# A change to a kernel

A Trainium2 kernel in raw Bass. Each change is traced through the code before it is run; then its result is given, and at the end why.

## The inputs

The reference program's inputs, by name, type and shape:

~~~text
x: float32 [8, 512, 2048]
ctx_4096: float32 [8, 512, 2048]
L0_ffn_W: float32 [2048, 2048]
L0_ffn_bias: float32 [2048]
L0_ffn_A: float32 [16, 16, 2048]
L0_ffn_Bf: float32 [16, 2048, 16]
L0_ffn_coeffs: float32 [16]
L0_ffn_scales: float32 [16]
~~~

## The kernel

This version passes the check below. Parts that the changes do not touch are left out, as marked.

~~~python
from contextlib import ExitStack
import numpy as np
import concourse.bass as bass
from concourse import mybir
F32 = mybir.dt.float32
F16 = mybir.dt.float16
I32 = mybir.dt.int32
ALU = mybir.AluOpType
ACT = mybir.ActivationFunctionType
AX = mybir.AxisListType
T = 128
BATCH, L, D = 8, 512, 2048
TB = L // T
WC = 512
CH = 256
CHUNKS = D // CH
N = BATCH * CHUNKS
SUB = CH // T
XB, VB, LB = 3, 2, 5
LAG, KQ, WR = 14, 4, 3
UNFOLD_FROM = 8
PW, PREPARED = 4, 8
TOPK = int(2 * np.log(L))
KEPT2 = TOPK - 8
NEG = -3.0e38
EPS = 1e-5
ROWS = BATCH * L
TILES = ROWS // T
OT = D // T
DB = D // T
EXPERTS, RANK = 16, 16
ER = EXPERTS * RANK // T
W_SCALE = 2.0 ** 14
H_SCALE = 2.0 ** 10
LAG_SCALE = 2.0 ** 12
EXP_BITS = 0x7F800000
INV_BITS = 0x7F000000
ROOT_BITS = 0x5F3759DF
LINKS, TILE_LINKS, ROOT_LINKS = 12, 9, 14
def position_order():
    p = np.arange(T)
    return np.concatenate([p, 2 * T - 1 - p, 2 * T + p, L - 1 - p])
def lag_order():
    n = np.arange(1, T)
    return np.concatenate([[T], n, [0], 2 * T - n])
# ... lines 46 to 77 left out
def lags_of(weights):
    return weights.rearrange("p (h a l) -> p h a l", h=2, a=2)
def at_least(engine, sem, value):
    if isinstance(value, int) and value <= 0:
        return
    engine.wait_ge(sem, value)
def wait_apart(nc, engine, sem, value, cell):
    at_least(engine, sem, value)
    nc.vector.memset(cell, 0.0)
# ... lines 87 to 120 left out
class Shared:
    def __init__(self, nc, ctx, x, values, consts):
        sb = lambda name, shape, dt=F32: ctx.enter_context(nc.sbuf_tensor(name, shape, dt))
        sem = lambda name: ctx.enter_context(nc.semaphore(name))
# ... lines 125 to 139 left out
    def load_x(self, sp, n):
        sp.dma_start(self.xs[n % XB][:, :, :], chunk_of(self.x, n)).then_inc(self.x_in[n % XB], 16)
    def load_v(self, sp, n):
        sp.dma_start(self.vs[n % VB][:, :, :], chunk_of(self.values, n)).then_inc(self.v_in[n % VB], 16)
        sp.dma_start(self.last[n % LB][:, :], last_row_of(self.values, n).partition_broadcast(T)
                     ).then_inc(self.last_in[n % LB], 16)
    def load_fold(self, sp):
        sp.dma_start(self.fold[:], self.consts["fold"]).then_inc(self.const_in[0], 16)
    def load_matrices(self, sp):
        for name, dst in (("inv", self.inv), ("lags", self.lags), ("ident16", self.ident16), ("out", self.outm)):
            sp.dma_start(dst[:], self.consts[name]).then_inc(self.const_in[1], 16)
def columns_of(n):
    return slice((n % CHUNKS) * CH, (n % CHUNKS + 1) * CH)
def chunk_of(dram, n):
    return dram[n // CHUNKS, :, columns_of(n)].rearrange("(k p) d -> p k d", p=T)
def parts_of(dram, n):
    return dram[n // CHUNKS, :, :, columns_of(n)].rearrange("k p d -> p k d")
def last_row_of(dram, n):
    return dram[n // CHUNKS, 3 * T, columns_of(n)]
def flow(nc, shared, x, W, A, Bf, coeffs, scales, parts, x1s, hrow, bias, whi, wlo, wscale, out):
# ... lines 160 to 162 left out
    part_rows = parts.rearrange("b k p d -> (b k p) d")
    windows = CHUNKS * (BATCH - 1) + LAG + CHUNKS
    with ExitStack() as ctx:
        sb = lambda name, shape, dt=F32: ctx.enter_context(nc.sbuf_tensor(name, shape, dt))
        sem = lambda name: ctx.enter_context(nc.semaphore(name))
# ... lines 168 to 175 left out
        with ExitStack() as early:
            pre = lambda name, shape, dt=F32: early.enter_context(nc.sbuf_tensor(name, shape, dt))
# ... lines 178 to 185 left out
        attn = sb("f_attn", [T, D])
# ... lines 187 to 200 left out
        rows = [sb(f"a_rows{i}", [T, D]) for i in range(2)]
# ... lines 202 to 236 left out
        ps = ctx.enter_context(nc.psum_tensor("a_ps", [T, 4, 2, CH], F32))
        f_ps = ctx.enter_context(nc.psum_tensor("f_ps", [T, TB, WC], F32))
# ... lines 239 to 290 left out
        f_raised = sem("a_f_raised")
        parts_out = sem("a_parts_out")
        rows_in = [sem(f"a_rows_in{i}") for i in range(2)]
        rows_summed = sem("a_rows_summed")
# ... lines 295 to 306 left out
        b_weighted = sem("p_b_weighted")
        delta_mm = sem("p_delta_mm")
        pw_added = sem("p_w_added")
        pw_link = sem("p_link")
        pw_scale_known = sem("p_w_scale_known")
        pw_scaled = sem("p_w_scaled")
        p_hi_done = sem("p_hi_done")
        p_lo_done = sem("p_lo_done")
        pw_summed = sem("p_w_summed")
        p_hi_turned = sem("p_hi_turned")
        p_lo_turned = sem("p_lo_turned")
        p_hi_out = sem("p_hi_out")
        p_lo_out = sem("p_lo_out")
        scale_out = sem("p_scale_out")
        x_bn_done = sem("p_bn_done")
        x_mv_done = sem("p_mv_done")
        x_var_done = sem("p_var_done")
        x_link = sem("p_x_link")
        w_in = [sem(f"f_w_in{i}") for i in range(WR)]
        w_read = sem("f_w_read")
        h_in = [sem(f"f_h_in{i}") for i in range(4)]
        h_out = sem("f_h_out")
        x1_out = sem("f_x1_out")
        attn_in = sem("f_attn_in")
        row_added = sem("f_row_added")
        bn_done = sem("f_bn_done")
        mv_done = sem("f_mv_done")
        f_var_done = sem("f_var_done")
        f_link = sem("f_link")
        f_gain_done = sem("f_gain_done")
        f_shift_done = sem("f_shift_done")
        h_done = sem("f_h_done")
        hi_done = sem("f_hi_done")
        hi_copied = sem("f_hi_copied")
        lo_done = sem("f_lo_done")
        product_mm = sem("f_product_mm")
        y_done = sem("f_y_done")
        y_added = sem("f_y_added")
        x1p_in = sem("f_x1p_in")
        scale_in = sem("f_scale_in")
        bias_in = sem("f_bias_in")
        bias_added = sem("f_bias_added")
        out_out = sem("f_out_out")
        block = ctx.enter_context(nc.Block())
        def stats_tile(w):
            if 1 <= w <= 4:
                return w - 1
            if w >= 5 and (w - 5) % CHUNKS < 4 and (w - 5) // CHUNKS < BATCH - 2:
                return TB * ((w - 5) // CHUNKS + 1) + (w - 5) % CHUNKS
            return None
        def rows_job(w):
            return sum(stats_tile(i) is not None or row_tile(i) is not None for i in range(w % 2, w + 1, 2))
        def row_tile(w):
            if w >= 9 and (w - 9) % CHUNKS < 4 and (w - 9) // CHUNKS < BATCH:
                return TB * ((w - 9) // CHUNKS) + (w - 9) % CHUNKS
            return None
        def product_window(w):
            b, i = divmod(w - LAG, CHUNKS)
            return (b, i) if 0 <= b < BATCH else None
        def folded_once(n):
            return UNFOLD_FROM <= n < LAG
        def turned_by_dma(n):
            at = product_window(n)
            return n < N and at is not None
        def halved_odd(n):
            return turned_by_dma(n)
        def odd_joins(n):
            return SUB * sum(halved_odd(i) for i in range(n))
        def dma_turns(n):
            return sum(turned_by_dma(i) for i in range(n))
        def finished_group(w):
            at = product_window(w - 1)
            return 4 * at[0] + at[1] // 2 if at and at[1] % 2 else None
        @block.sync
        def _(sp):
            def load_x(n):
                if n < N:
                    at_least(sp, q_mm, 2 * (n - XB + 1))
                    shared.load_x(sp, n)
            def load_v(n):
                if n >= N:
                    return
                at_least(sp, v_mm, 2 * (n - VB + 1))
                at_least(sp, z_added, n - LB + 1)
                shared.load_v(sp, n)
            def load_rows(w):
                m, r = stats_tile(w), row_tile(w)
                if m is None and r is None:
                    return
                at_least(sp, rows_done, sum(stats_tile(i) is not None for i in range(w - 1)))
                at_least(sp, lo_done, sum(row_tile(i) is not None for i in range(w - 1)))
                at_least(sp, pw_summed, 2 * min(w - 2, PREPARED))
                source = r if m is None else m + TB
                sp.dma_start(rows[w % 2][:, :], x_rows[source * T:(source + 1) * T, :]).then_inc(rows_in[w % 2], 16)
            def load_attn(r, early):
                if r >= TILES:
                    return
                at_least(sp, row_added, r)
                if r == 0 and early:
                    sp.wait_ge(delta_mm, TB * OT)
                cols = slice(0, D) if r % TB else slice(0, D - CH) if early else slice(D - CH, D)
                sp.wait_ge(parts_out, 16 * (CHUNKS * (r // TB + 1) - (r % TB == 0 and early)))
                sp.dma_start(attn[:, cols], part_rows[r * T:(r + 1) * T, cols]).then_inc(attn_in, 16)
            def store_parts(n):
                sp.wait_ge(out_moved, n + 1)
                sp.dma_start(parts_of(parts, n), so[:, :, :]).then_inc(parts_out, 16)
            def turn_weights(n):
                at_least(sp, w0_mm, 2 * n)
                for part, written in enumerate((scaled, w_low)):
                    sp.wait_ge(written, SUB * (n + 1))
                    sp.dma_start_transpose(w_lag[:, part, :, :], w_row[:, part, :, :].rearrange("p g l -> p (g l)")
                                           ).then_inc(w_dma, 16)
            def store_x1(w, r):
                sp.wait_ge(row_added, r + 1)
                sp.dma_start(x1s[r * T:(r + 1) * T, :], rows[w % 2][:, :]).then_inc(x1_out, 16)
            def store_h(r):
                sp.wait_ge(hi_done, r + 1)
                sp.dma_start(hrow[0, r * T:(r + 1) * T, :], row_hi[:, :]).then_inc(h_out, 16)
                sp.wait_ge(lo_done, r + 1)
                sp.dma_start(hrow[1, r * T:(r + 1) * T, :], row_lo[:, :]).then_inc(h_out, 16)
            def unit_read(u):
                g, q = u // 4, u % 4
                if u < 0:
                    return
                if q == 3:
                    sp.wait_ge(product_mm, TB * (g + 1))
                else:
                    sp.wait_ge(w_read, 3 * g + q + 1)
            def load_weights(u):
                if u >= 16 * BATCH:
                    return
                unit_read(u - WR)
                o, q = u % 16 // 4, u % 4
                for dst, source in ((w_hi, whi), (w_lo, wlo)):
                    sp.dma_start(dst[u % WR][:, :, :, :].rearrange("p a k o -> p (a k o)"),
                                 source[:, o, q].rearrange("p a k o -> p (a k o)")).then_inc(w_in[u % WR], 16)
            def load_h(b, q):
                if b >= BATCH:
                    return
                unit_read(16 * (b - 1) + 12 + q)
                sp.wait_ge(h_out, 32 * TB * (b + 1))
                cols = slice(q * KQ * T, (q + 1) * KQ * T)
                for dst, part in ((h_hi, 0), (h_lo, 1)):
                    sp.dma_start_transpose(dst[q][:, :, :], hrow[part, b * L:(b + 1) * L, cols]).then_inc(h_in[q], 16)
            def load_group(g):
                if g >= 4 * BATCH:
                    return
                b, cols = g // 4, slice(g % 4 * WC, (g % 4 + 1) * WC)
                at_least(sp, y_done, TB * g)
                sp.dma_start(scale_sb[:, :], wscale[cols].partition_broadcast(T)).then_inc(scale_in, 16)
                at_least(sp, bias_added, g)
                sp.dma_start(bias_sb[:, :], bias[cols].partition_broadcast(T)).then_inc(bias_in, 16)
                at_least(sp, out_out, 16 * g)
                sp.wait_ge(x1_out, 16 * TB * (b + 1))
                sp.dma_start(x1p[:, :, :], x1s[b * L:(b + 1) * L, cols].rearrange("(i p) d -> p i d", p=T)
                             ).then_inc(x1p_in, 16)
            def store_group(g):
                b, cols = g // 4, slice(g % 4 * WC, (g % 4 + 1) * WC)
                if g == 4 * BATCH - 1:
                    for t in range(TB):
                        sp.wait_ge(y_added, TB * g + t + 1)
                        sp.dma_start(out[b, t * T:(t + 1) * T, cols], x1p[:, t, :]).then_inc(out_out, 16)
                    return
                sp.wait_ge(y_added, TB * (g + 1))
                sp.dma_start(out[b, :, cols].rearrange("(i p) d -> p i d", p=T), x1p[:, :, :]).then_inc(out_out, 16)
            def load_tile(n):
                if n >= OT:
                    return
                if n < 2:
                    sp.wait_ge(x_bn_done, TB)
                elif n < PW:
                    sp.wait_ge(b_packed, 2 * ER)
                else:
                    sp.wait_ge(p_lo_done, n - PW + 1)
                sp.dma_start(w_sb[:, n % PW, :], W[n * T:(n + 1) * T, :]).then_inc(pw_in[n % PW], 16)
            def turn_high(n):
                sp.wait_ge(p_hi_done, n + 1)
                at_least(sp, p_hi_out, 16 * (n - 1))
                sp.dma_start_transpose(p_hi_t[n % 2][:, :, :], p_hi[n % 2][:, :]).then_inc(p_hi_turned, 16)
            def turn_low(n):
                sp.wait_ge(p_lo_done, n + 1)
                at_least(sp, p_lo_out, 16 * n)
                sp.dma_start_transpose(p_lo_t[:, :, :], p_lo[n % 2][:, :]).then_inc(p_lo_turned, 16)
            def tile_of(dram, n):
                return dram[:, n // TB, :, n % TB].rearrange("p q k o -> p q (k o)")
            def store_high(n):
                sp.wait_ge(p_hi_turned, 16 * (n + 1))
                sp.dma_start(tile_of(whi, n), p_hi_t[n % 2][:, :, :].rearrange("p (q k) o -> p q (k o)", k=KQ)
                             ).then_inc(p_hi_out, 16)
            def store_low(n):
                sp.wait_ge(p_lo_turned, 16 * (n + 1))
                sp.dma_start(tile_of(wlo, n), p_lo_t[:, :, :].rearrange("p (q k) o -> p q (k o)", k=KQ)
                             ).then_inc(p_lo_out, 16)
            def load_first_rows(k, dst):
                sp.dma_start(dst, x_rows[k * T:(k + 1) * T, :]).then_inc(px_in[k], 16)
            load_first_rows(0, rows[0][:, :])
            load_first_rows(1, rows[1][:, :])
            load_first_rows(2, w_sb[:, 0, :])
            load_first_rows(3, w_sb[:, 1, :])
# ... lines 506 to 511 left out
            shared.load_x(sp, 1)
            sp.dma_start(b_in_sb, Bf.rearrange("e (p i) r -> p e (i r)", i=OT)).then_inc(b_in, 16)
            per = EXPERTS // ER
            for h in range(ER):
                for vec, dst in ((coeffs, mix), (scales, mix2)):
                    part = vec[h * per:(h + 1) * per].unsqueeze(1).broadcast_to([per, RANK])
                    sp.dma_start(dst[:, h:h + 1], part.unsqueeze(2)).then_inc(mix_in, 16)
            load_x(2)
            sp.dma_start(a_sb[:, :, :], A.rearrange("(h e) r d -> (e r) h d", h=ER)).then_inc(a_in, 16)
            for n in range(2):
                load_tile(n)
            load_rows(1)
            load_v(2)
            for n in range(2, PW):
                load_tile(n)
            for w in range(windows + 1):
                r, g, at = row_tile(w), finished_group(w), product_window(w)
                made = 1 < w <= PREPARED + 1
                unit = 2 * (w - LAG)
                if 0 < w <= PREPARED:
                    load_rows(w + 1)
                load_x(w + 3)
                if r is not None and r % TB == 0:
                    load_attn(r, False)
                if made:
                    turn_high(2 * w - 4)
                if at:
                    load_weights(unit + 2)
                if at and at[1] == 0 and at[0] > 0:
                    for q in range(2, 4):
                        load_h(at[0], q)
                if g is not None:
                    store_group(g)
                    load_group(g + 1)
                if row_tile(w - 1) is not None:
                    store_h(row_tile(w - 1))
                if w > PREPARED:
                    load_rows(w + 1)
                if at and at[1] == 7:
                    for q in range(2):
                        load_h(at[0] + 1, q)
                if r is not None:
                    store_x1(w, r)
                    if r % TB < TB - 1:
                        load_attn(r + 1, True)
                if made:
                    store_high(2 * w - 4)
                    turn_low(2 * w - 4)
                    load_tile(2 * w - 4 + PW)
                    turn_high(2 * w - 3)
                    store_low(2 * w - 4)
                if w == LAG - 1:
                    sp.wait_ge(p_hi_out, 16 * OT)
                    sp.wait_ge(p_lo_out, 16 * OT)
                    sp.wait_ge(scale_out, 16 * OT)
                    load_weights(0)
                    load_weights(1)
                    load_group(0)
                if turned_by_dma(w):
                    turn_weights(w)
                if at:
                    load_weights(unit + 3)
                load_v(w + 3)
                if w == LAG - 1:
                    for q in range(4):
                        load_h(0, q)
                if made:
                    store_high(2 * w - 3)
                if 1 < w <= PREPARED:
                    turn_low(2 * w - 3)
                    load_tile(2 * w - 3 + PW)
                    store_low(2 * w - 3)
                if w == PREPARED + 2:
                    turn_low(OT - 1)
                    store_low(OT - 1)
                if PREPARED + 1 <= w < PREPARED + 1 + TB:
                    for n in range(TB * (w - PREPARED - 1), TB * (w - PREPARED)):
                        sp.dma_start(wscale[n * T:(n + 1) * T].unsqueeze(1), down[:, n:n + 1]).then_inc(scale_out, 16)
                if 1 <= w <= N:
                    store_parts(w - 1)
                if w >= CHUNKS and w % CHUNKS == 0 and w // CHUNKS <= BATCH:
                    load_attn(TB * (w // CHUNKS - 1), True)
            sp.wait_ge(out_out, 16 * (4 * BATCH - 1 + TB))
        @block.tensor
        def _(pe):
            def fold_matmul(pair, j, k, source):
                return nc.tensor.matmul(ps[:, pair, j, :], fold[:, k, :], source, start=True, stop=True)
            def fold_two(pair, j, terms):
                for i, (k, source) in enumerate(terms):
                    mm = nc.tensor.matmul(ps[:, pair, j, :], fold[:, k, :], source, start=(i == 0), stop=(i == 1))
                return mm
            def values(n):
                pe.wait_ge(v_folded, n + 1)
                at_least(pe, w0_used, 2 * (n - 1))
                if folded_once(n):
                    fold_two(2, 0, ((0, tv[:, 0, :]), (0, tv[:, 1, :])))
                    fold_two(2, 1, ((2, tv[:, 2, :]), (4, tv[:, 3, :]))).then_inc(v_mm, 1)
                    fold_two(3, 0, ((1, tv[:, 2, :]), (1, tv[:, 3, :])))
                    fold_two(3, 1, ((3, tv[:, 0, :]), (5, tv[:, 1, :]))).then_inc(v_mm, 1)
                    return
# ... lines 612 to 616 left out
            def upper(n):
                pe.wait_ge(v_moved, n + 1)
                fold_matmul(2, 0, 0, tv[:, 1, :])
                fold_matmul(2, 1, 2, tv[:, 3, :]).then_inc(u_mm, 1)
                pe.wait_ge(v_patched, n + 1)
                fold_matmul(3, 0, 1, tv[:, 3, :])
                fold_matmul(3, 1, 3, tv[:, 1, :]).then_inc(u_mm, 1)
            def queries(n):
                pe.wait_ge(q_folded, n + 1)
                q = xs[n % XB]
                if n < 2:
                    pe.wait_ge(u_moved, n + 1)
                else:
                    pe.wait_ge(out_moved, n - 1)
                fold_matmul(2, 0, 0, q[:, 0, :])
# ... lines 632 to 636 left out
            def lags(pair, h, mm_done):
                sums, differences = 2 * h, 2 * h + 1
                for k in range(2):
                    for cls in range(2):
                        main = sums if cls == k else differences
                        out = ps[:, pair + k, cls, :]
                        extra = cls == 0
                        for constant, part in ((0, 0), (0, 1), (1, 0)):
                            mm = nc.tensor.matmul(out, lag_mat[:, constant, 2 * cls + k, :], w_lag[:, part, main::TB, :],
                                                  start=(constant + part == 0), stop=(constant == 1 and not extra))
                        if extra:
                            other = differences if k == 0 else sums
# ... lines 649 to 652 left out
            def turn_weights(n):
                for part, written in enumerate((scaled, w_low)):
                    turned = ps[:, part, :, :].rearrange("p j c -> p (j c)").bitcast(F16)
                    pe.wait_ge(w_low, SUB * (n + 1))
                    pe.wait_ge(written, SUB * (n + 1))
                    for i in range(SUB * TB):
                        mm = nc.tensor.transpose(turned[:, i * T:(i + 1) * T],
                                                 w_row[:, part, i // TB, i % TB * T:(i % TB + 1) * T],
                                                 shared.ident16[:, :])
                    mm.then_inc(w_turned, 1)
            def upper_lags(n):
                if turned_by_dma(n):
                    pe.wait_ge(w_dma, 32 * dma_turns(n + 1))
                else:
                    pe.wait_ge(w_moved, 2 * (n + 1 - dma_turns(n + 1)))
                lags(0, 1, w1_mm)
            def lower_lags(n):
                if n + 1 < N:
                    pe.wait_ge(q_used, 2 * (n + 2))
                else:
                    pe.wait_ge(out_moved, n)
                lags(2, 0, w0_mm)
# ... lines 675 to 690 left out
            def output(n):
                if n + 2 < N:
                    pe.wait_ge(u_moved, n + 3)
                    pe.wait_ge(u_patched, n + 3)
                else:
                    pe.wait_ge(w0_used, 2 * (n + 1))
                pe.wait_ge(z_added, n + 1)
                for j, z in enumerate((zu, zf)):
                    for i, (k0, s0, k1, s1) in enumerate(((0, 0, 3, 3), (2, 1, 1, 2))):
                        nc.tensor.matmul(ps[:, 2 + j, i, :], outm[:, k0, :], z[:, s0, :], start=True, stop=False)
                        mm = nc.tensor.matmul(ps[:, 2 + j, i, :], outm[:, k1, :], z[:, s1, :], start=False, stop=True)
                    mm.then_inc(out_mm, 1)
# ... lines 703 to 727 left out
            def turn_b(h):
                at_least(pe, b_weighted, h)
                turned_b = f_ps[:, :, :].rearrange("p a (i o) -> p (a i) o", o=T)
                for i in range(OT):
                    if i % 8 == 0:
                        pe.wait_ge(b_packed, 2 * h + i // 8 + 1)
                    packed = b_sb[2 * h + i // 8].rearrange("p a (i o) -> p (a i) o", o=T)
                    mm = nc.tensor.transpose(turned_b[:, i, :], packed[:, i % 8, :], ident)
                mm.then_inc(b_turned, 1)
            def delta(n, j):
                at_least(pe, pw_added, TB * (n - 1) + j + 1)
                for h in range(ER):
                    mm = nc.tensor.matmul(f_ps[:, j, :], bt_sb[:, h, n * T:(n + 1) * T],
                                          a_sb[:, h, j * WC:(j + 1) * WC], start=(h == 0), stop=(h == ER - 1))
                mm.then_inc(delta_mm, 1)
            def fill(w, at, i):
                if i < 3 and 1 <= w <= PREPARED:
                    delta(2 * w - 2, i + 1)
                if 3 <= i < 7 and 1 <= w <= PREPARED:
                    delta(2 * w - 1, i - 3)
                if i == 7 and w < PREPARED:
                    delta(2 * w, 0)
                product(at, i)
# ... lines 751 to 791 left out
        def _(act):
            def copy(out, source, **how):
                return nc.scalar.activation(out, source, ACT.Copy, **how)
            def normalise(n):
                if n >= N:
                    return
                act.wait_ge(shared.x_in[n % XB], 16 * (n // XB + 1))
                at_least(act, stat_done, n // CHUNKS)
                gain = stat[:, n // CHUNKS % 2]
                for k in range(TB):
                    op = nc.scalar.activation(xs[n % XB][:, k, :], xs[n % XB][:, k, :], ACT.Identity,
                                              bias=gain[:, 1, k:k + 1], scale=gain[:, 0, k:k + 1])
                op.then_inc(q_normed, 1)
            def double_last(n):
                if n >= N:
                    return
                act.wait_ge(shared.last_in[n % LB], 16 * (n // LB + 1))
                at_least(act, v_lowered, n)
                copy(twice[:, :], last[n % LB][:, :], scale=2.0).then_inc(doubled, 1)
            def raise_upper(n):
                act.wait_ge(w1_used, 2 * (n + 1))
                copy(tu[0:1, 0, :], last[n % LB][0:1, :], scale=L * LAG_SCALE).then_inc(u_raised, 1)
            def raise_lower(n):
                act.wait_ge(w0_used, 2 * (n + 1))
                copy(tf[0:1, 0, :], last[n % LB][0:1, :], scale=L * LAG_SCALE).then_inc(f_raised, 1)
# ... lines 817 to 829 left out
            def move_spectrum(n, dst, mm, moved, patched):
                act.wait_ge(mm, 2 * n + 1)
                copy(dst[:, 4:6, :], ps[:, 2, :, :])
                copy(dst[:, 0:2, :], ps[:, 2, :, :]).then_inc(moved, 1)
                act.wait_ge(mm, 2 * n + 2)
                copy(dst[:, 2, :], ps[:, 3, 0, :], scale=rows_but_0[:, 0:1])
                copy(dst[:, 3, :], ps[:, 3, 1, :])
                act.wait_ge(moved, n + 1)
                copy(dst[0:1, 4, :], ps[0:1, 3, 0, :]).then_inc(patched, 1)
            def move_values(n):
                at_least(act, w0_used, 2 * (n - 1))
                move_spectrum(n, vk[n % 2], v_mm, v_moved, v_patched)
            def move_upper(n):
                move_spectrum(n, uk[n % 2], u_mm, u_moved, u_patched)
            def move_lags(n):
                at_least(act, w0_mm, 2 * n)
                for part in range(2):
                    act.wait_ge(w_turned, 2 * (n - dma_turns(n)) + part + 1)
                    copy(w_lag[:, part, :, :].rearrange("p i c -> p (i c)"),
                         ps[:, part, :, :].rearrange("p j c -> p (j c)").bitcast(F16)).then_inc(w_moved, 1)
            def part_corr(n):
                at_least(act, out_moved, n - 1)
                for g in range(SUB):
                    act.wait_ge(corr_mm, SUB * n + g + 1)
                    if halved_odd(n):
                        copy(side[:, g, T:2 * T], corr[:, g, 3 * T:4 * T])
                        copy(side[:, g, 0:1], corr[:, g, 2 * T:2 * T + 1]).then_inc(odd_moved, 1)
                    else:
                        copy(side[:, g, :], corr[:, g, 2 * T:4 * T]).then_inc(odd_moved, 1)
            def exponents(n):
                at_least(act, kept, SUB * n)
                for g in range(SUB):
                    act.wait_ge(max_negated, SUB * n + g + 1)
                    act.wait_ge(corr_mm, SUB * (n + 1))
                    nc.scalar.activation(wts[:, g, :], corr[:, g, :], ACT.Exp, bias=minus_max[:, g:g + 1]
                                         ).then_inc(exp_done, 1)
            def copy_far(n):
                for g in range(SUB):
                    act.wait_ge(kept, SUB * n + g + 1)
                    copy(side[:, g, :].rearrange("p (h l) -> p h l", h=2), lags_of(corr[:, g, :])[:, :, 1, :]
                         ).then_inc(far_copied, 1)
            def scale(n):
                at_least(act, w_turned, 2 * (n - dma_turns(n)))
                at_least(act, w_dma, 32 * dma_turns(n))
                for g in range(SUB):
                    act.wait_ge(share_known, SUB * n + g + 1)
                    act.wait_ge(lags_folded, SUB * n + g + 1)
                    copy(w_row[:, 0, g, :], corr[:, g, :], scale=share[:, g:g + 1]).then_inc(scaled, 1)
            def copy_output(n):
                act.wait_ge(out_mm, 2 * (n + 1))
                at_least(act, out_moved, n)
                act.wait_ge(lags_folded, SUB * min(n + 2, N))
                copy(skew[:, :, :], ps[:, 2:4, 1, :]).then_inc(out_copied, 1)
            def row_normalise(w, r):
                act.wait_ge(f_shift_done, r + 1)
                act.wait_ge(x1_out, 16 * (r + 1))
                nc.scalar.activation(rows[w % 2][:, :], rows[w % 2][:, :], ACT.Identity, bias=f_shift[:, 0:1],
                                     scale=f_gain[:, 0:1]).then_inc(h_done, 1)
            def row_high(w, r):
                act.wait_ge(h_done, r + 1)
                at_least(act, h_out, 32 * r)
                copy(row_hi[:, :], rows[w % 2][:, :]).then_inc(hi_done, 1)
                if r < TB:
                    act.wait_ge(hi_done, r + 1)
                    at_least(act, lo_done, r)
                    copy(f_ps[:, :, :].rearrange("p a c -> p (a c)"), row_hi[:, :]).then_inc(hi_copied, 1)
            def tile_sums(w, n):
                act.wait_ge(pw_added, TB * (n + 1))
                at_least(act, pw_scale_known, n - 1)
                act.wait_ge(rows_done, w)
                at_least(act, pw_summed, n)
                nc.scalar.activation(rows[w % 2][:, :], w_sb[:, n % PW, :], ACT.Abs, accum_out=sums_w[n % 2][:, :]
                                     ).then_inc(pw_summed, 1)
            def tile_scaled(n):
                q = n % PW
                act.wait_ge(pw_scale_known, n + 1)
                copy(w_sb[:, q, :], w_sb[:, q, :], scale=up[n % 2][:, 0:1]).then_inc(pw_scaled, 1)
            def tile_high(n):
                act.wait_ge(pw_scaled, n + 1)
                at_least(act, p_hi_turned, 16 * (n - 1))
                at_least(act, p_lo_done, n - 1)
                copy(p_hi[n % 2][:, :], w_sb[:, n % PW, :]).then_inc(p_hi_done, 1)
# ... lines 912 to 964 left out
        def _(pool):
            def pairs(t):
                return t.rearrange("p (a j) c -> p j a c", j=2)
            def add(whole, part, op):
                return nc.gpsimd.tensor_tensor(whole, whole, part, op)
            def fold_values(n):
                if n >= N:
                    return
                v = vs[n % VB]
                pool.wait_ge(shared.v_in[n % VB], 16 * (n // VB + 1))
                at_least(pool, u_mm, 2 * n)
                by_half = pairs(v[:, :, :])
                nc.gpsimd.tensor_tensor(tv[:, 0:2, :], by_half[:, 0], by_half[:, 1], ALU.add).then_inc(v_paired, 1)
                pool.wait_ge(v_paired, n + 1)
                pool.wait_ge(doubled, n + 1)
                add(tv[:, 0:2, :], twice[:, :].unsqueeze(1).broadcast_to([T, 2, CH]), ALU.subtract
                    ).then_inc(v_lowered, 1)
                pool.wait_ge(v_lowered, n + 1)
                halved = nc.gpsimd.tensor_tensor(tv[:, 2:4, :], by_half[:, 0], by_half[:, 1], ALU.subtract)
                if folded_once(n):
                    halved.then_inc(v_folded, 1)
                    return
                halved.then_inc(v_halved, 1)
                pool.wait_ge(v_halved, n + 1 - sum(folded_once(i) for i in range(n)))
                by_half = pairs(tv[:, :, :])
                nc.gpsimd.tensor_tensor(v[:, 0:2, :], by_half[:, 0], by_half[:, 1], ALU.add)
                nc.gpsimd.tensor_tensor(v[:, 2:4, :], by_half[:, 0], by_half[:, 1], ALU.subtract
                                        ).then_inc(v_folded, 1)
            def fold_queries(n):
                if n >= N:
                    return
                q = xs[n % XB]
                pool.wait_ge(q_normed, n + 1)
                at_least(pool, q_folded, n)
                nc.gpsimd.tensor_tensor(tq[:, 0:2, :], q[:, 0:2, :], q[:, 2:4, :], ALU.add)
                nc.gpsimd.tensor_tensor(tq[:, 2:4, :], q[:, 0:2, :], q[:, 2:4, :], ALU.subtract
                                        ).then_inc(q_halved, 1)
                pool.wait_ge(q_halved, n + 1)
                by_half = pairs(tq[:, :, :])
                nc.gpsimd.tensor_tensor(q[:, 0:2, :], by_half[:, 0], by_half[:, 1], ALU.add)
                nc.gpsimd.tensor_tensor(q[:, 2:4, :], by_half[:, 0], by_half[:, 1], ALU.subtract
                                        ).then_inc(q_folded, 1)
            def add_products(n):
                pool.wait_ge(q_used, 2 * (n + 1))
                add(prod[:, 0:2, :], term[:, 0:2, :], ALU.add).then_inc(prod_added, 1)
                nc.gpsimd.tensor_tensor(prod[:, 2:4, :], term[:, 2:4, :], prod[:, 2:4, :], ALU.subtract
                                        ).then_inc(prod_added, 1)
            def add_upper(n):
                pool.wait_ge(w1_used, 2 * (n + 1))
                add(zu[:, 2:4, :], tu[:, 2:4, :], ALU.subtract)
                pool.wait_ge(u_raised, n + 1)
                add(zu[:, 0:2, :], tu[:, 0:2, :], ALU.add).then_inc(zu_added, 1)
            def add_lower(n):
                pool.wait_ge(w0_used, 2 * (n + 1))
                add(zv[:, 0:2, :], tw[:, 0:2, :], ALU.add)
                add(zv[:, 2:4, :], tw[:, 2:4, :], ALU.subtract).then_inc(z_paired, 1)
                add(zf[:, 2:4, :], tf[:, 2:4, :], ALU.subtract)
                pool.wait_ge(f_raised, n + 1)
                add(zf[:, 0:2, :], tf[:, 0:2, :], ALU.add)
                pool.wait_ge(z_paired, n + 1)
                pool.wait_ge(zu_added, n + 1)
                add(zu[:, 0:2, :], zv[:, 0:2, :], ALU.add)
                add(zu[:, 2:4, :], zv[:, 2:4, :], ALU.add).then_inc(z_added, 1)
            def add_row(w, r):
                pool.wait_ge(rows_in[w % 2], 16 * rows_job(w))
                pool.wait_ge(attn_in, 16 * (r + r // TB + 2))
                add(rows[w % 2][:, :], attn[:, :], ALU.add).then_inc(row_added, 1)
            def add_bias(g):
                pool.wait_ge(x1p_in, 16 * (g + 1))
                pool.wait_ge(bias_in, 16 * (g + 1))
                add(x1p[:, :, :], bias_sb[:, :].unsqueeze(1).broadcast_to([T, TB, WC]), ALU.add
                    ).then_inc(bias_added, 1)
            def add_group(g):
                pool.wait_ge(bias_added, g + 1)
                for t in range(TB):
                    pool.wait_ge(y_done, TB * g + t + 1)
                    add(x1p[:, t, :], y[:, t, :], ALU.add).then_inc(y_added, 1)
            nc.gpsimd.memset(rows_but_0[:, :], 1.0).then_inc(mask_set, 1)
            pool.wait_ge(mask_set, 1)
            nc.gpsimd.memset(rows_but_0[0:1, :], 0.0).then_inc(mask_set, 1)
            def tile_low(n):
                pool.wait_ge(p_hi_done, n + 1)
                at_least(pool, p_lo_turned, 16 * (n - 1))
                nc.gpsimd.tensor_tensor(p_lo[n % 2][:, :], w_sb[:, n % PW, :], p_hi[n % 2][:, :], ALU.subtract
                                        ).then_inc(p_lo_done, 1)
            fold_values(0)
# ... lines 1051 to 1054 left out
            for w in range(windows + 1):
                r, g, at = row_tile(w), finished_group(w), product_window(w)
                if 0 < w < N:
                    add_products(w)
                if g is not None:
                    add_group(g)
                if 1 <= w <= N:
                    add_upper(w - 1)
                if 1 <= w <= N:
                    add_lower(w - 1)
                if r is not None:
                    add_row(w, r)
                if w == PREPARED + 2:
                    tile_low(OT - 1)
                if 1 < w <= PREPARED + 1:
                    tile_low(2 * w - 4)
                fold_queries(w + 2)
                fold_values(w + 2)
                if 1 < w <= PREPARED:
                    tile_low(2 * w - 3)
                if at and at[1] % 2 == 1:
                    add_bias(4 * at[0] + at[1] // 2)
        @block.vector
        def _(dve):
            def product(out, a, b):
                return nc.vector.tensor_tensor(out, a, b, ALU.mult)
            def twice_over(spectrum):
                return spectrum.rearrange("p j c -> p (j c)").unsqueeze(1).broadcast_to([T, 2, 2 * CH])
            def paired(blocks):
                return blocks.rearrange("p (a j) c -> p a (j c)", a=2)
            def four_over(spectrum):
                return spectrum.rearrange("p j c -> p (j c)").unsqueeze(1).unsqueeze(1).broadcast_to([T, 2, 2, 2 * CH])
            def both(blocks):
                return blocks.rearrange("p b (a j) c -> p b a (j c)", a=2)
            def multiply_queries(n):
                v = vk[n % 2]
                dve.wait_ge(v_patched, n + 1)
                at_least(dve, corr_mm, SUB * n)
                at_least(dve, kept, SUB * n)
                at_least(dve, z_added, n - 1)
                dve.wait_ge(q_mm, 2 * n + 1)
                product(paired(prod[:, :, :]), twice_over(ps[:, 2, :, :]), paired(v[:, 0:4, :])).then_inc(q_used, 1)
                dve.wait_ge(q_mm, 2 * n + 2)
                product(paired(term), twice_over(ps[:, 3, :, :]), paired(v[:, 2:6, :])).then_inc(q_used, 1)
            def multiply_upper(n):
                u = uk[n % 2]
                at_least(dve, out_mm, 2 * n)
                dve.wait_ge(w1_mm, 2 * n + 1)
                dve.wait_ge(u_patched, n + 1)
                product(paired(zu[:, :, :]), twice_over(ps[:, 0, :, :]), paired(u[:, 0:4, :])).then_inc(w1_used, 1)
                dve.wait_ge(w1_mm, 2 * n + 2)
                product(paired(tu[:, :, :]), twice_over(ps[:, 1, :, :]), paired(u[:, 2:6, :])).then_inc(w1_used, 1)
            def multiply_lower(n):
                at_least(dve, z_added, n)
                dve.wait_ge(w0_mm, 2 * n + 1)
                product(both(zvf[:, :, :, :]), four_over(ps[:, 2, :, :]), both(vu[n % 2][:, :, 0:4, :])
                        ).then_inc(w0_used, 1)
                dve.wait_ge(w0_mm, 2 * n + 2)
                dve.wait_ge(prod_added, 2 * min(n + 2, N))
                product(both(twf[:, :, :, :]), four_over(ps[:, 3, :, :]), both(vu[n % 2][:, :, 2:6, :])
                        ).then_inc(w0_used, 1)
            def part_corr(n):
                for g in range(SUB):
                    dve.wait_ge(odd_moved, SUB * n + g + 1)
                    if halved_odd(n):
                        sines, near, far = corr[:, g, 2 * T + 1:3 * T], side[:, g, 1:T], side[:, g, T + 1:2 * T]
                        nc.vector.tensor_tensor(near, sines, far, ALU.subtract)
                        nc.vector.tensor_tensor(far, sines, far, ALU.add).then_inc(odd_joined, 1)
                        dve.wait_ge(odd_joined, odd_joins(n) + g + 1)
                    even, odd = corr[:, g, 0:2 * T], corr[:, g, 2 * T:4 * T]
                    nc.vector.tensor_tensor(odd, even, side[:, g, :], ALU.subtract)
                    nc.vector.tensor_tensor(even, even, side[:, g, :], ALU.add).then_inc(corr_folded, 1)
            def largest(n):
                for g in range(SUB):
                    wait_apart(nc, dve, corr_folded, SUB * n + g + 1, idle[:, 7 * g:7 * g + 1])
                    nc.vector.max(top_a[:, g, :], corr[:, g, :]).then_inc(top_a_found, 1)
                for g in range(SUB):
                    dve.wait_ge(top_a_found, SUB * n + g + 1)
                    nc.vector.tensor_scalar(minus_max[:, g:g + 1], top_a[:, g, 0:1], -1.0, None, ALU.mult
                                            ).then_inc(max_negated, 1)
# ... lines 1135 to 1164 left out
            def weights_low(n):
                for g in range(SUB):
                    dve.wait_ge(scaled, SUB * n + g + 1)
                    dve.wait_ge(lags_folded, SUB * n + g + 1)
                    nc.vector.scalar_tensor_tensor(out=w_row[:, 1, g, :], in0=corr[:, g, :], scalar=share[:, g:g + 1],
                                                   in1=w_row[:, 0, g, :], op0=ALU.mult, op1=ALU.subtract
                                                   ).then_inc(w_low, 1)
            def close_statistics(w):
                m = stats_tile(w - 1)
                if m is None or m % TB < TB - 1:
                    return
                of = m // TB + 1
                gain, columns = stat[:, of % 2, :, :], slice((m - TB + 1) % (2 * TB), m % (2 * TB) + 1)
                dve.wait_ge(rows_done, m + 1)
                dve.wait_ge(q_normed, CHUNKS * (of - 1))
                link, base = root_link, ROOT_LINKS * (of - 1)
                nc.vector.scalar_tensor_tensor(out=s_veps[:, :], in0=squares[:, columns], scalar=1.0 / D, in1=eps4[:, :],
# ... lines 1182 to 1185 left out
                for i in range(3):
# ... lines 1187 to 1190 left out
                    nc.vector.tensor_tensor(s_sq[:, :], s_sq[:, :], s_root[:, :], ALU.mult).then_inc(link, 1)
                    dve.wait_ge(link, at + 4)
                    nc.vector.scalar_tensor_tensor(out=s_sq[:, :], in0=s_sq[:, :], scalar=-0.5, in1=three_halves[:, :],
                                                   op0=ALU.mult, op1=ALU.add).then_inc(link, 1)
                    dve.wait_ge(link, at + 5)
                    nc.vector.tensor_tensor(gain[:, 0, :] if i == 2 else s_root[:, :], s_root[:, :], s_sq[:, :], ALU.mult
                                            ).then_inc(link, 1)
                dve.wait_ge(link, base + ROOT_LINKS)
                nc.vector.tensor_tensor(gain[:, 1, :], minus_mean[:, columns], gain[:, 0, :], ALU.mult
                                        ).then_inc(stat_done, 1)
            def part_output(n):
                dve.wait_ge(out_copied, n + 1)
                at_least(dve, parts_out, 16 * n)
                by_sign = so[:, :, :].rearrange("p (j s) c -> p s j c", s=2)
                even, odd = ps[:, 2:4, 0, :], skew[:, :, :]
                nc.vector.tensor_tensor(by_sign[:, 0], even, odd, ALU.add)
                nc.vector.tensor_tensor(by_sign[:, 1], even, odd, ALU.subtract).then_inc(out_moved, 1)
            def row_statistics(w, r):
                dve.wait_ge(row_added, r + 1)
                for j in range(4):
                    op = nc.vector.bn_stats(f_bn[:, j, :], rows[w % 2][:, j * WC:(j + 1) * WC])
                op.then_inc(bn_done, 1)
                wait_apart(nc, dve, bn_done, r + 1, idle[:, 6:7])
                nc.vector.bn_aggr(f_mv[:, :], f_bn[:, :, :].rearrange("p a s -> p (a s)")).then_inc(mv_done, 1)
                dve.wait_ge(mv_done, r + 1)
                nc.vector.tensor_scalar(f_veps[:, :], f_mv[:, 1:2], EPS, None, ALU.add).then_inc(f_var_done, 1)
            def row_gain(r):
                dve.wait_ge(f_var_done, r + 1)
                inverse_root_of_tile(nc, dve, f_veps[:, :], f_root[:, :], f_sq[:, :], f_gain[:, :], H_SCALE, f_link,
                                     TILE_LINKS * r).then_inc(f_gain_done, 1)
                dve.wait_ge(f_gain_done, r + 1)
                nc.vector.tensor_scalar(f_shift[:, :], f_mv[:, 0:1], f_gain[:, 0:1], -1.0, ALU.mult, ALU.mult
                                        ).then_inc(f_shift_done, 1)
            def row_low(w, r):
                dve.wait_ge(hi_done, r + 1)
                at_least(dve, h_out, 32 * r)
                high = row_hi[:, :]
                if r < TB:
                    dve.wait_ge(hi_copied, r + 1)
                    high = f_ps[:, :, :].rearrange("p a c -> p (a c)")
                nc.vector.tensor_tensor(row_lo[:, :], rows[w % 2][:, :], high, ALU.subtract).then_inc(lo_done, 1)
            def scale_group(g):
                dve.wait_ge(scale_in, 16 * (g + 1))
                for t in range(TB):
                    dve.wait_ge(product_mm, TB * g + t + 1)
                    at_least(dve, y_added, TB * (g - 1) + t + 1)
                    product(y[:, t, :], f_ps[:, t, :], scale_sb[:, :]).then_inc(y_done, 1)
            def first_statistics(k, source):
                dve.wait_ge(px_in[k], 16)
                for j in range(4):
                    op = nc.vector.bn_stats(x_bn[k][:, j, :], source[:, j * WC:(j + 1) * WC])
                op.then_inc(x_bn_done, 1)
# ... lines 1243 to 1256 left out
            def weigh(h):
                dve.wait_ge(b_turned, h + 1)
                by_row = bt_sb[:, h, :].rearrange("e (p i) -> e i p", i=OT)
                nc.vector.tensor_scalar(by_row, f_ps[:, :, :].rearrange("p a (i o) -> p (a i) o", o=T), mix[:, h:h + 1],
                                        None, ALU.mult).then_inc(b_weighted, 1)
            def tile_add(n, j):
                if j == 0:
                    dve.wait_ge(pw_in[n % PW], 16 * (n // PW + 1))
                dve.wait_ge(delta_mm, TB * n + j + 1)
                part = w_sb[:, n % PW, j * WC:(j + 1) * WC]
                nc.vector.tensor_tensor(part, part, f_ps[:, j, :], ALU.add).then_inc(pw_added, 1)
# ... lines 1268 to 1335 left out
def program(nc, x, values, W, bias, A, Bf, coeffs, scales, consts, out):
    parts = nc.dram_tensor("parts_scratch", [BATCH, 4, T, D], F32, kind="Internal").ap()
    x1s = nc.dram_tensor("x1_scratch", [ROWS, D], F32, kind="Internal").ap()
    hrow = nc.dram_tensor("h_scratch", [2, ROWS, D], F16, kind="Internal").ap()
    whi = nc.dram_tensor("whi_scratch", [T, D // WC, DB // KQ, TB, KQ, T], F16, kind="Internal").ap()
    wlo = nc.dram_tensor("wlo_scratch", [T, D // WC, DB // KQ, TB, KQ, T], F16, kind="Internal").ap()
    wscale = nc.dram_tensor("wscale_scratch", [D], F32, kind="Internal").ap()
    with ExitStack() as ctx:
        shared = Shared(nc, ctx, x, values, consts)
        flow(nc, shared, x, W, A, Bf, coeffs, scales, parts, x1s, hrow, bias, whi, wlo, wscale, out)
_INS = ["x", "ctx_4096", "L0_ffn_W", "L0_ffn_bias", "L0_ffn_A", "L0_ffn_Bf", "L0_ffn_coeffs", "L0_ffn_scales"]
def kernel(**inputs):
# ... lines 1348 to 1351 left out
    for name in _INS:
# ... lines 1353 to 1357 left out
        args.append(nc.dram_tensor(f"in_{name}_dram", a.shape, mybir.dt.from_np(a.dtype), kind="ExternalInput").ap())
    for name, a in transform_matrices().items():
        a = np.ascontiguousarray(a if a.dtype == np.float16 else a.astype(np.float32))
        arrays[f"const_{name}_dram"] = a
        consts[name] = nc.dram_tensor(f"const_{name}_dram", a.shape, mybir.dt.from_np(a.dtype), kind="ExternalInput").ap()
    out = nc.dram_tensor("out_0_dram", (BATCH, L, D), F32, kind="ExternalOutput").ap()
# ... lines 1364 to 1367 left out
~~~

## The check

Each version is built for the chip and then run in the instruction-level simulator with its race detector on. The run must end, and the outputs must be finite and agree with the reference within bounds. A version can fail by a data race, a semaphore race, a deadlock, NaN or inf, wrong values, a read of memory that it has not written, or a refusal by the build. The simulator fills memory that was never written with NaN and refuses most reads of bytes that still belong to an earlier tile.

## Change 1, to the kernel above

~~~diff
--- before.py
+++ after.py
@@ -327,7 +327,6 @@
         h_in = [sem(f"f_h_in{i}") for i in range(4)]
         h_out = sem("f_h_out")
         x1_out = sem("f_x1_out")
-        attn_in = sem("f_attn_in")
         row_added = sem("f_row_added")
         bn_done = sem("f_bn_done")
         mv_done = sem("f_mv_done")
@@ -398,15 +397,6 @@
                 at_least(sp, pw_summed, 2 * min(w - 2, PREPARED))
                 source = r if m is None else m + TB
                 sp.dma_start(rows[w % 2][:, :], x_rows[source * T:(source + 1) * T, :]).then_inc(rows_in[w % 2], 16)
-            def load_attn(r, early):
-                if r >= TILES:
-                    return
-                at_least(sp, row_added, r)
-                if r == 0 and early:
-                    sp.wait_ge(delta_mm, TB * OT)
-                cols = slice(0, D) if r % TB else slice(0, D - CH) if early else slice(D - CH, D)
-                sp.wait_ge(parts_out, 16 * (CHUNKS * (r // TB + 1) - (r % TB == 0 and early)))
-                sp.dma_start(attn[:, cols], part_rows[r * T:(r + 1) * T, cols]).then_inc(attn_in, 16)
             def store_parts(n):
                 sp.wait_ge(out_moved, n + 1)
                 sp.dma_start(parts_of(parts, n), so[:, :, :]).then_inc(parts_out, 16)
@@ -417,7 +407,7 @@
                     sp.dma_start_transpose(w_lag[:, part, :, :], w_row[:, part, :, :].rearrange("p g l -> p (g l)")
                                            ).then_inc(w_dma, 16)
             def store_x1(w, r):
-                sp.wait_ge(row_added, r + 1)
+                sp.wait_ge(row_added, 16 * (r + 1))
                 sp.dma_start(x1s[r * T:(r + 1) * T, :], rows[w % 2][:, :]).then_inc(x1_out, 16)
             def store_h(r):
                 sp.wait_ge(hi_done, r + 1)
@@ -531,8 +521,6 @@
                 if 0 < w <= PREPARED:
                     load_rows(w + 1)
                 load_x(w + 3)
-                if r is not None and r % TB == 0:
-                    load_attn(r, False)
                 if made:
                     turn_high(2 * w - 4)
                 if at:
@@ -552,8 +540,6 @@
                         load_h(at[0] + 1, q)
                 if r is not None:
                     store_x1(w, r)
-                    if r % TB < TB - 1:
-                        load_attn(r + 1, True)
                 if made:
                     store_high(2 * w - 4)
                     turn_low(2 * w - 4)
@@ -589,8 +575,6 @@
                         sp.dma_start(wscale[n * T:(n + 1) * T].unsqueeze(1), down[:, n:n + 1]).then_inc(scale_out, 16)
                 if 1 <= w <= N:
                     store_parts(w - 1)
-                if w >= CHUNKS and w % CHUNKS == 0 and w // CHUNKS <= BATCH:
-                    load_attn(TB * (w // CHUNKS - 1), True)
             sp.wait_ge(out_out, 16 * (4 * BATCH - 1 + TB))
         @block.tensor
         def _(pe):
@@ -1027,8 +1011,9 @@
                 add(zu[:, 2:4, :], zv[:, 2:4, :], ALU.add).then_inc(z_added, 1)
             def add_row(w, r):
                 pool.wait_ge(rows_in[w % 2], 16 * rows_job(w))
-                pool.wait_ge(attn_in, 16 * (r + r // TB + 2))
-                add(rows[w % 2][:, :], attn[:, :], ALU.add).then_inc(row_added, 1)
+                pool.wait_ge(parts_out, 16 * CHUNKS * (r // TB + 1))
+                nc.gpsimd.dma_start(rows[w % 2][:, :], part_rows[r * T:(r + 1) * T, :], accum_op=ALU.add
+                                    ).then_inc(row_added, 16)
             def add_bias(g):
                 pool.wait_ge(x1p_in, 16 * (g + 1))
                 pool.wait_ge(bias_in, 16 * (g + 1))
@@ -1206,7 +1191,7 @@
                 nc.vector.tensor_tensor(by_sign[:, 0], even, odd, ALU.add)
                 nc.vector.tensor_tensor(by_sign[:, 1], even, odd, ALU.subtract).then_inc(out_moved, 1)
             def row_statistics(w, r):
-                dve.wait_ge(row_added, r + 1)
+                dve.wait_ge(row_added, 16 * (r + 1))
                 for j in range(4):
                     op = nc.vector.bn_stats(f_bn[:, j, :], rows[w % 2][:, j * WC:(j + 1) * WC])
                 op.then_inc(bn_done, 1)
~~~

### Trace

1. The diff, hunk by hunk.
 - The declaration of `attn_in` goes; the buffer `attn` stays allocated.
 - `load_attn` goes, with its waits on `row_added`, `delta_mm` and `parts_out`.
 - `store_x1` waits for `16 * (r + 1)` on `row_added`.
 - The three calls of `load_attn` in the SP loop go.
 - `add_row` on Pool waits for `parts_out`, then issues an accumulating DMA from `part_rows` into `rows[w % 2]`, adding 16 to `row_added`.
 - `row_statistics` waits for `16 * (r + 1)`.

2. Names. The printed users of `row_added` are `load_attn` (gone), `store_x1` and `row_statistics` (both rescaled) and `add_row`. `attn_in` was used only by `load_attn` and `add_row`. No printed line keeps an old count. The left-out loops of DVE and Activation cannot be read.

3. Legality of the new DMA. It is issued from `nc.gpsimd`, and the Trainium skill's DMA page ties accumulation during a DMA to the GpSimd path. Source and destination are both float32, [128, 2048], with partitions in dim 0 and a contiguous 8 KiB row. No destination element is named twice. No space is added. Nothing is refused here by any stated rule.

4. Is the source written before it is read? For r=0 (w=9), `pool.wait_ge(parts_out, 16 * CHUNKS * (r // TB + 1))` is 128, that is, stores of chunks 0 to 7. Could a store of chunk 8 contribute early increments? `store_parts(8)` waits for `out_moved` 9, and `part_output(8)` first waits for `parts_out` 16*8=128. So store 8 starts only after 128 is reached, and each store waits for the one before. For r=28 the wait is 1024, all 64 chunks. The wait closes the read of DRAM.

5. Is the destination ready? `pool.wait_ge(rows_in[w % 2], 16 * rows_job(w))` precedes the DMA, so the x rows have landed before the read-modify-write. The next load of the same slot, `load_rows(w+2)`, waits for `lo_done` summed over `range(w + 1)`, which includes tile r. `row_low` for r follows `hi_done`, which follows `h_done`, `f_shift_done` and the statistics of r. The slot is safe from being overwritten, provided `row_added` really marks completion of DMA r.

6. Deadlock? At w=9 Pool now waits itself for `parts_out` 128; before, it waited for `attn_in`, whose DMA waited for that same value at SP window 9. `store_parts(7)` stands at the end of SP window 8, and chunk 7 needs Pool's `add_lower(7)` in Pool window 8, ahead of `add_row(9, 0)`. `multiply_lower(7)` wants `prod_added` 18, which `add_products(8)` of window 8 gives. At w=65 (r=28), `store_parts(63)` is in SP window 64. The wait adds no cycle that the printed lines show.

7. Removed waits. The wait on `delta_mm` protected `attn`, which presumably lies over early buffers; nothing writes `attn` now. The wait of `load_attn` on `row_added` did another job: `at_least(sp, row_added, r)` put addition r-1 before the load for r, hence before `add_row` r. What does that now?

8. Formerly the increment came from a Pool instruction, by 1. Now it comes from a DMA: 16 partial increments of one from engines that finish independently. The Trainium skill's DMA page warns that with two DMAs in flight on one semaphore, a wait for 16·(k+1) can pass before DMA k has landed, because the later DMA's early completions fill the count. So the question is whether DMA r+1 can be issued before DMA r is complete. Pool itself has no wait on `row_added` after issuing.

9. Steady windows, w=9 to 10. Between `add_row(9, 0)` and `add_row(10, 1)`, Pool runs `add_products(10)`, which wants `q_used` 22, and `add_lower(9)`, which wants `w0_used` 20; both come from DVE. If `row_statistics(9, 0)` stands before one of these in DVE's loop, DMA 0 is ordered before DMA 1. That loop is left out, so this stays open.

10. The last batch, where those waits vanish. Row tiles 28 to 31 fall at w=65 to 68, and N=64, so `add_products`, `add_upper` and `add_lower` are not called, and both folds return at once. Take w=66 (r=29) and w=67 (r=30).
 - After `add_row(66, 29)`: `product_window(66)` divides 52 by 8, giving (6, 4). 4 is even, so there is no `add_bias`.
 - Window 67: `finished_group(67)` uses `product_window(66)`, i=4, so None and no `add_group`.
 - Then `add_row(67, 30)`: waits for `rows_in[1]` and for `parts_out` 1024, already met.

 Only `rows_in[1]` is left to give an order.

11. Does `load_rows(67)` follow DMA 29? SP issues it in window 66 (`if w > PREPARED`), before `store_x1(66, 29)`, which is the first SP wait on `row_added` 480. Its own wait on `lo_done` counts row tiles at i in `range(66)`, that is r=0 to 28, value 29: tile 28, not 29. `rows_done` concerns statistics tiles long finished, and `pw_summed` is complete. Ahead of it in window 66, `store_group(25)` wants `y_added` 104, from Pool's `add_group(25)`, which stands before `add_row(66)`. `load_group(26)` wants `x1_out` 16*4*7=448, rows to 27. `store_h(28)` wants `hi_done` and `lo_done` 29. None needs DMA 29.

12. So DMA 30 can be issued while DMA 29 is in flight. `row_statistics(66, 29)` and `store_x1(66, 29)` wait for 480; DMA 29 may have given 8 of its 16 and DMA 30 another 8, and the wait passes with part of `rows[0]` not yet added. By contrast `x1_out` is kept apart: `store_h(r)` in window w+1 precedes `store_x1` of r+1, and its chain runs through `act.wait_ge(x1_out, 16 * (r + 1))`. No such line exists for `row_added`. Both DMAs go on Pool's queue, but the same page says completion on one queue is not ordered across the engines.

13. Other pairs, briefly. For w=65 to 66, `add_bias(25)` and `add_group(25)` lie between; `y_done` comes from DVE's left-out order, so this may be closed. For w=67 to 68, `add_bias(26)` waits for x1p, and `add_group(26)` again depends on DVE's order. The pair 66/67 needs none of these.

14. Weighing. Operands, source, slot reuse and progress all hold. The fault is the shared DMA semaphore `row_added`: two increments from unordered DMAs can meet one wait, and bytes read behind that wait then lack their order too, a data race that follows from the semaphore race. Whether the detector reports it depends on its treating two Pool DMAs as unordered, which the skill's account supports. The forecast is a semaphore race, with a pass possible if the detector takes one queue as in order.

Verdict before the run: it fails with a semaphore race (chance of passing: 30 in 100).

### Result

The version failed with a semaphore race.

~~~text
SemaphoreRace: Pool (I-20950) increments semaphore 215:f_row_added from 480 to 496 and is not ordered after SP (I-2089)'s wait for it >= 480, which can be met by Pool (I-20947) (incremented it to 480) and also by this update: on hardware the wait may pass after either.
~~~

## Trying a fix

Step 12 found this fault. I-20947 is DMA 29, raising `f_row_added` to 480; I-20950 is DMA 30, raising it to 496; I-2089 is the wait in `store_x1(66, 29)`. `add_row` must not issue DMA r before `row_added` reaches `16 * r`.

~~~diff
--- before.py
+++ after.py
@@ -1013,4 +1013,5 @@
                 pool.wait_ge(rows_in[w % 2], 16 * rows_job(w))
                 pool.wait_ge(parts_out, 16 * CHUNKS * (r // TB + 1))
+                at_least(pool, row_added, 16 * r)
                 nc.gpsimd.dma_start(rows[w % 2][:, :], part_rows[r * T:(r + 1) * T, :], accum_op=ALU.add
                                     ).then_inc(row_added, 16)
~~~

DMA r now starts only after all increments up to `16 * r` have arrived. Its own increments are thus ordered after those counted by the waits of `store_x1` and `row_statistics` for tile r-1, for every r. Pool waits only for a DMA it issued earlier, so no cycle appears. The remaining risk is an order that the removed SP waits or the old Pool addition gave to left-out code, hidden by this first report. Chance of passing: 86 in 100.

The patched version passed the check.

The run confirms that the added wait closes the race and brings no deadlock, though the version was not run on a chip. It cures the fault: DMA r starts only when DMA r-1 is complete. Given up is the overlap of consecutive accumulations, and later Pool work queues behind the wait. Placing `load_rows(w + 1)` behind `store_x1(w, r)` would likely order the pair too; that was not run.

## Why change 1 failed

The deciding rule, in the Trainium skill's DMA page: a DMA adds to its semaphore engine by engine, so an intermediate count does not tell whose bytes have landed.

Before the change, Pool's addition gave one increment, and `at_least(sp, row_added, r)` in `load_attn` put addition r-1 before the load that `add_row` needed.

A chip could be harmed: by that page `store_x1` or `row_statistics` could read rows only partly added (not run).

The trace in hindsight. The forecast was right. Steps 10 to 12 decided it, and they hold when recounted.

Step 7's "presumably lies over early buffers" is a guess at left-out lines. Steps 9 and 13 depend on DVE's unprinted loop; the result names only the pair of windows 66 and 67. The patched version no longer depends on that loop for this order, since `add_row` itself waits.

The result settles step 14's doubt: the detector does not take the increments of these two Pool DMAs as ordered. The data race that step 14 derives is absent from the patched version, where a count of `16 * (r + 1)` can be reached only by the complete DMAs up to r.

To carry over. When a compute instruction's increment becomes a DMA's, check for every consecutive pair with a wait for the count between the two, the last trips included, that the next DMA on that semaphore cannot be issued before the earlier one's increments have all arrived or each wait on them has passed. Waits dropped along with a removed load may have been what kept them apart.
